# A change to a kernel

A Trainium2 kernel in raw Bass. Each change is traced through the code before it is run; then its result is given, and at the end why.

## The inputs

From the reference program:

~~~python
kernel_name = 'mk_gnn_preln_d2_gnn_r32_00f11a'
~~~

The reference program's inputs, by name, type and shape:

~~~text
x: float32 [3125, 256]
src: int32 [53125]
dst: int32 [53125]
edge_attr_64: float32 [53125, 64]
edge_weight: float32 [53125]
L0_gnn_w1: float32 [64, 256]
L0_gnn_b1: float32 [256]
L0_gnn_w2: float32 [256, 256]
L0_gnn_b2: float32 [256]
L0_gnn_ln_w: float32 [256]
L0_gnn_ln_b: float32 [256]
L0_gnn_wq: float32 [256, 256]
L0_gnn_bq: float32 [256]
L0_gnn_wk: float32 [256, 256]
L0_gnn_bk: float32 [256]
L0_gnn_wv: float32 [256, 256]
L0_gnn_bv: float32 [256]
L0_gnn_wo: float32 [256, 256]
L0_gnn_bo: float32 [256]
L0_gnn_gate: float32 [1]
L1_gnn_W: float32 [256, 256]
L1_gnn_a_l: float32 [1, 4, 64]
L1_gnn_a_r: float32 [1, 4, 64]
~~~

## The kernel

This version passes the check below. Parts that the changes do not touch are left out, as marked.

~~~python
from contextlib import ExitStack
import numpy as np
import concourse.bass as bass
from concourse import mybir
ALU = mybir.AluOpType
ACT = mybir.ActivationFunctionType
AX = mybir.AxisListType
DVE = mybir.EngineType.DVE
PE = mybir.EngineType.PE
ACT_ENGINE = mybir.EngineType.Activation
F32 = mybir.dt.float32
BF16 = mybir.dt.bfloat16
I32 = mybir.dt.int32
P = 128
EPS = 1e-5
BIG = 2.0 ** 100
NEW = 2.0 ** 110
FAR = 2.0 ** 120
SLOPE = 0.2
TINY = 1e-16
AHEAD = 2
class Step:
    def __init__(self, k, u, unroll, total):
        self.k, self.u, self.unroll, self.total = k, u, unroll, total
    def back(self, d):
        return Step(self.k, self.u - d, self.unroll, self.total)
    @property
    def n(self):
        return self.k * self.unroll + self.u
    def real(self):
        return not isinstance(self.k, int) or 0 <= self.n < self.total
    def first(self, count):
        return isinstance(self.k, int) and self.n < count
    def slot(self, ring):
        return self.u % ring
    def turn(self, ring):
        return self.k * (self.unroll // ring) + self.u // ring
def run(eng, total, unroll, lag, body):
    head = min(-(-(lag + max(unroll, 4)) // unroll), total // unroll)
    tail = total // unroll
    def turn(k, steps):
        for u in range(steps):
            body(Step(k, u, unroll, total))
    for k in range(head):
        turn(k, unroll)
    if tail > head:
        with eng.Fori(head, tail) as k:
            turn(k, unroll)
    for k in range(tail, -(-(total + lag) // unroll)):
        turn(k, min(unroll, total + lag - k * unroll))
def gnn_kernel(nc, x, src, dst, edge_attr_64, edge_weight, w1, b1, w2, b2, ln_w, ln_b, wq, bq, wk, bk,
               wv, bv, wo, bo, gate, W, a_l, a_r, out):
    N, H = x.shape
    E, RBF = edge_attr_64.shape
# ... lines 55 to 57 left out
    HE = HD1 + 1
    NT = -(-N // P)
    NLAST = N - (NT - 1) * P
    COLS = 16
    NBLK = -(-E // (P * COLS))
    CC = NBLK * COLS
    REST = E - (NBLK - 1) * P * COLS
    RP, RR = REST // COLS, REST % COLS
    QUADS = CC // 4
    GJ = 2
    GE = GJ * P
    NG = (E + NT * (GE - 1)) // GE
    NG = -(-NG // 4) * 4
    NS = NG * GE
    MINUSED = -(-E // GE)
    REC = H + 4
    KVX = 3 * H
    HR = NH1 * HE
    HP = HR + NH1
    ROW1 = HP + 3 * NH1 // 2
    SKIP = 65536.0
    BG = 4
    NB = NG // BG
    ME = BG + 1
    PARTS = 3 * NH1
    assert NS < SKIP and N < NT * P and QUADS % 8 == 0 and NT % 5 == 0 and NT % 4 == 1
    rec_dram = nc.dram_tensor("sorted_edges", [NS + NT * GE, REC], F32, kind="Internal").ap()
    kvx_dram = nc.dram_tensor("node_kvx", [N, KVX], F32, kind="Internal").ap()
    row1_dram = nc.dram_tensor("node_row1", [N, ROW1], F32, kind="Internal").ap()
    with ExitStack() as ctx:
        def sb(name, shape, dt=F32):
            return ctx.enter_context(nc.sbuf_tensor(name, shape, dt))
        def sem(name):
            return ctx.enter_context(nc.semaphore(name))
        iota1 = sb("iota1", [P, P])
        iota_g = sb("iota_g", [P, NG])
        row_no = sb("row_no", [P, 1])
        ident = sb("ident", [P, P])
        ident_b = sb("ident_b", [P, P], BF16)
        upper = sb("upper", [P, P])
# ... lines 98 to 117 left out
        st6 = sb("st6", [P, NT, 6])
        work = sb("work", [P, NT * CC + NT * CC // 2])
        oh = work[:, NT * CC:].bitcast(BF16).rearrange("p (b c) -> p b c", b=NT)
        rank = work[:, 0:NT * CC].rearrange("p (b c) -> p b c", b=NT)
        acc0 = work[:, 0:NT * H].rearrange("p (t n) -> p t n", t=NT)
        acc1 = work[:, NT * H:NT * (H + NH1 * HE)].rearrange("p (t n) -> p t n", t=NT)
        hl = sb("hl", [P, NT, NH1])
        den = sb("den", [P, NT, NH1])
# ... lines 126 to 130 left out
        gend = sb("gend", [P, NT])
        off = sb("off", [P, NT])
        zg_f = sb("zg_f", [P, 3 * NT])
        zg_i = sb("zg_i", [P, NT], I32)
        gt_f = sb("gt_f", [P, NG])
        gt_i = sb("gt_i", [P, 16 + NG + 24], I32)
        meta_s = sb("meta_s", [P, NG, GJ, 2])
        arena_n = 13056
        arena = sb("arena", [P, arena_n])
        at = [0]
        def carve(n):
            v = arena[:, at[0]:at[0] + n]
            at[0] += n
            assert at[0] <= arena_n, at[0]
            return v
        rbf = carve(2 * COLS * RBF).rearrange("p (s c n) -> p s c n", s=2, c=COLS)
        rbfT = carve(2 * 2 * P).rearrange("p (s c e) -> p s c e", s=2, c=2)
        hidT = carve(2 * 4 * 2 * P).rearrange("p (s m h e) -> p s m h e", s=2, m=2, h=2)
        rows_at = at[0]
        carve(4 * 4 * REC)
        recA = work[:, NT * H:NT * H + 8 * 4 * REC].rearrange("p (s c n) -> p s c n", s=8, c=4)
        src_i = carve(CC).bitcast(I32)
        dst_i = carve(CC).bitcast(I32)
        cut_in = carve(CC)
        part_i = carve(CC).bitcast(I32)
        pos_f = carve(CC)
        zrows = carve(GJ * REC)
        meta_in = carve(4 * CC).rearrange("p (c n) -> p c n", n=4)
        at[0] = rows_at
        kvx_st = carve(4 * KVX).rearrange("p (s n) -> p s n", s=4)
        xnT = carve(2 * H).rearrange("p (s c e) -> p s c e", s=2, c=2)
        ended = carve(2 * NG).rearrange("p (s n) -> p s n", s=2)
        assert at[0] <= rows_at + 4 * 4 * REC
        at[0] = 0
        recB = carve(8 * GJ * REC).rearrange("p (s c n) -> p s c n", s=8, c=GJ)
        kvx_low = carve(4 * GJ * KVX).rearrange("p (s c n) -> p s c n", s=4, c=GJ)
        kvx_high = work[:, NT * H:NT * H + 4 * GJ * KVX].rearrange("p (s c n) -> p s c n", s=4, c=GJ)
        assert 4 * GJ * KVX <= NT * NH1 * HE
        prod = carve(GJ * H).rearrange("p (c n) -> p c n", c=GJ)
        msgP = carve(2 * GJ * H).rearrange("p (s c n) -> p s c n", s=2, c=GJ)
        msgA = carve(2 * GJ * H).rearrange("p (s c n) -> p s c n", s=2, c=GJ)
        at[0] = 0
        aT = carve(2 * H).rearrange("p (s c e) -> p s c e", s=2, c=2)
        h2 = carve(2 * H).rearrange("p (s n) -> p s n", s=2)
        isnan = carve(2 * H).bitcast(I32).rearrange("p (s n) -> p s n", s=2)
        zeros = carve(H)
        row1 = carve(4 * HR).rearrange("p (s n) -> p s n", s=4)
        hrp = carve(NT * (ROW1 - HR)).rearrange("p (t n) -> p t n", t=NT)
        hr_rest = carve(2 * NT * NH1).rearrange("p (s t n) -> p s t n", s=2, t=NT)
        hal = carve(2 * H).rearrange("p (s n) -> p s n", s=2)
        har = carve(2 * H).rearrange("p (s n) -> p s n", s=2)
        at[0] = 0
        row1_g = carve(16 * GJ * ROW1).rearrange("p (s c n) -> p s c n", s=16, c=GJ)
        msg1 = carve(2 * GJ * NH1 * HE).rearrange("p (s c n) -> p s c n", s=2, c=GJ)
        pen = carve(4 * GJ * P // 2).bitcast(BF16).rearrange("p (s n) -> p s n", s=4)
        hrT = carve(4 * GJ * P // 2).bitcast(BF16).rearrange("p (s n) -> p s n", s=4)
        gt_x, gt_y = (work[:, v:v + NB * ME].rearrange("p (b e) -> p b e", e=ME)
                      for v in (NT * (H + HR), NT * (H + HR) + NB * ME))
        apart = carve(NB * ME * ME).rearrange("p (b e f) -> p b e f", b=NB, e=ME)
        hq_flat = hq.rearrange("p t n -> p (t n)")
        oneh1 = hq_flat[:, 0:16 * GJ * P].rearrange("p (s c n) -> p s c n", s=16, c=GJ)
        onehT8 = hq_flat[:, 16 * GJ * P:24 * GJ * P].rearrange("p (s c n) -> p s c n", s=8, c=GJ)
        idxA = sb("idxA", [P, 8, 4], I32)
        idxB = sb("idxB", [P, 8, GJ], I32)
        srcB = sb("srcB", [P, 8, GJ])
        behind = NT * (H + NH1 * HE)
        oneh = work[:, behind:behind + 8 * GJ * P].rearrange("p (s c n) -> p s c n", s=8, c=GJ)
        behind += 8 * GJ * P
        onehT = work[:, behind:behind + 2 * GJ * P].rearrange("p (s c n) -> p s c n", s=2, c=GJ)
        away = sb("away", [P, 2, GJ, P])
        sc = sb("sc", [P, 2, GJ, NH0])
        smax = sb("smax", [P, 2, GJ])
        pe_ = sb("pe_", [P, 2, GJ, NH0])
        psum_ = sb("psum_", [P, 2, GJ])
        prec = sb("prec", [P, GJ])
        attn = sb("attn", [P, GJ, NH0])
        gmx = sb("gmx", [P, 2, NH1, ME])
        seen = sb("seen", [P, NH1, ME, ME])
        mfw = sb("mfw", [P, NH1, ME])
        zz = sb("zz", [P, BG + 1, NH1])
        hmx = sb("hmx", [P, 2, 2, BG + 1, NH1])
        mdiff = sb("mdiff", [P, 2, NH1])
        mscale = sb("mscale", [P, 2, NH1])
        ez = sb("ez", [P, BG * GJ, NH1])
        el = sb("el", [P, BG * GJ, NH1])
        es = sb("es", [P, BG * GJ, NH1])
        em = sb("em", [P, 2, BG * GJ, NH1])
        ew = sb("ew", [P, 2, BG * GJ, NH1])
        idxC = sb("idxC", [P, 4, BG, GJ], I32)
        srcC = sb("srcC", [P, 4, BG, GJ])
        selcol = sb("selcol", [P, NH1])
        sel = sb("sel", [P, NH1, P], BF16)
        ps = ctx.enter_context(nc.psum_tensor("ps", [P, 8, 512], F32))
        tr = (ps[:, 0, 0:2 * P], ps[:, 7, 0:2 * P])
        trh = (ps[0:PARTS, 0, 2 * P:4 * P], ps[0:PARTS, 7, 2 * P:4 * P])
        S = {}
        def s(name):
            if name not in S:
                S[name] = sem(name)
            return S[name]
        block = ctx.enter_context(nc.Block())
        def alone(eng):
            eng.sem_inc(s("waited_" + ("pool" if eng is nc.gpsimd else "dve")), 1)
        def tiles_of(eng, k, lag, count=8):
            _, values = nc.values_load_multi_w_load_instructions(
                gt_i[0:1, bass.ds(k * 8 + (16 - lag), count)], engines=(eng,), min_val=0, max_val=NT - 1,
                skip_runtime_bounds_check_because="the table's values are bounded by the minimum with NT - 1")
            return values
        def tiles16(eng, k, lag, half):
            _, values = nc.values_load_multi_w_load_instructions(
                gt_i[0:1, bass.ds(k * 16 + (16 - lag + 8 * half), 8)], engines=(eng,), min_val=0, max_val=NT - 1,
                skip_runtime_bounds_check_because="the table's values are bounded by the minimum with NT - 1")
            return values
        def rows_in(r):
            return s(f"kvx_in{r}") if r < 8 else s(f"scattered{r - 8}")
        def rows_base(r):
            return 32 * (NG // 8) if r < 8 else 16 * 4 * (QUADS // 8)
        def batch(st):
            return Step(st.k, st.u // BG, 16 // BG, NB)
        def heads_of(rows, st):
            return rows[:, st.slot(4), :].rearrange("p (h d) -> p h d", d=HE)[:, :, 0:HD1]
        def kvx_g(st):
            r = st.slot(8)
            return kvx_low[:, r, :, :] if r < 4 else kvx_high[:, r - 4, :, :]
        def row_bc(v, n):
            return v.partition_broadcast(P)
        @block.sync
        def _(sp):
            def chunks(w):
                return w.rearrange("(c p) n -> p c n", p=P)
# ... lines 261 to 291 left out
            def load_rbf(st):
                if not st.first(2):
                    sp.wait_ge(s("rbf_used"), 4 * st.n - 4)
                sp.dma_start(rbf[:, st.slot(2), :, :],
                             edge_attr_64[bass.ds(st.n * (P * COLS), P * COLS), :].rearrange(
                                 "(p j) n -> p j n", j=COLS)).then_inc(s(f"rbf_in{st.slot(2)}"), 16)
            for i in range(2):
                load_rbf(Step(0, i, 2, NBLK - 1))
            def store_kvx(st):
                i = st.n
                sp.wait_ge(s("xn_ready"), i + 1)
                sp.wait_ge(s("kv_ready"), i + 1)
                rows = NLAST if isinstance(i, int) and i == NT - 1 else P
                sp.dma_start(kvx_dram[bass.ds(i * P, rows), :], kvx_st[0:rows, st.slot(4), :]).then_inc(
                    s(f"kvx_out{st.slot(4)}"), 16)
                g = sp.value_load(zg_i[0:1, bass.ds(i, 1)], min_val=0, max_val=NG + NT - 1)
                sp.dma_start(rec_dram[bass.ds(g * GE, GE), :].rearrange("(p j) n -> p (j n)", j=GJ),
                             zrows[:, :]).then_inc(s("zeroed"), 16)
# ... lines 310 to 321 left out
            for r in range(8):
                sp.wait_ge(s(f"scattered{r}"), 16 * 4 * (QUADS // 8))
            def load_rec(st):
                if not st.first(8):
                    sp.wait_ge(s("msgP_ready"), st.n - 7)
                sp.dma_start(recB[:, st.slot(8), :, :].rearrange("p c n -> p (c n)"),
                             rec_dram[bass.ds(st.n * GE, GE), :].rearrange("(p j) n -> p (j n)", j=GJ)).then_inc(
                                 s(f"rec_in{st.slot(8)}"), 16)
            run(sp, NG, 8, 0, load_rec)
            def store_row1(st):
                i = st.n
                sp.wait_ge(s("row1_ready"), i + 1)
                rows = NLAST if isinstance(i, int) and i == NT - 1 else P
                sp.dma_start(row1_dram[bass.ds(i * P, rows), 0:HR], row1[0:rows, st.slot(4), :]).then_inc(
                    s(f"row1_out{st.slot(4)}"), 16)
            run(sp, NT, 4, 0, lambda st: store_row1(st) if st.real() else None)
            sp.wait_ge(s("hr_parts"), 1)
            sp.dma_start(row1_dram[0:(NT - 1) * P, HR:ROW1].rearrange("(t p) n -> p t n", p=P),
                         hrp[:, 0:NT - 1, :]).then_inc(s("hr_out"), 16)
            sp.dma_start(row1_dram[(NT - 1) * P:N, HR:ROW1], hrp[0:NLAST, NT - 1, :]).then_inc(s("hr_out"), 16)
            for i in range(0, NT - 1, 4):
                sp.wait_ge(s("out_ready"), i + 4)
                sp.dma_start(out[i * P:(i + 4) * P, :].rearrange("(t p) n -> p t n", p=P),
                             xs[:, i:i + 4, :]).then_inc(s("out_stored"), 16)
            sp.wait_ge(s("out_ready"), NT)
            sp.dma_start(out[(NT - 1) * P:N, :], xs[0:NLAST, NT - 1, :]).then_inc(s("out_stored"), 16)
            sp.wait_ge(s("out_stored"), 16 * (NT // 4 + 1))
        @block.gpsimd
        def _(pool):
            pool.memset(src_i[:, :], NT * P + P).then_inc(s("edge_fill"), 1)
            pool.memset(dst_i[:, :], 0).then_inc(s("edge_fill"), 1)
            pool.memset(cut_in[:, :], 0.0).then_inc(s("edge_fill"), 1)
            pool.memset(xs[:, NT - 1, :], 0.0).then_inc(s("x_fill"), 1)
            pool.iota(iota1[:, :], [[1, P]], base=1, channel_multiplier=0,
                      allow_small_or_imprecise_dtypes=True).then_inc(s("iota"), 1)
            pool.iota(row_no[:, :], [[0, 1]], base=1, channel_multiplier=1,
                      allow_small_or_imprecise_dtypes=True).then_inc(s("iota"), 1)
            pool.iota(iota_g[:, :], [[1, NG]], base=0, channel_multiplier=0,
                      allow_small_or_imprecise_dtypes=True).then_inc(s("iota"), 1)
            pool.memset(ones[:, :], 1.0).then_inc(s("const"), 1)
            pool.memset(gt_i[:, :], 0).then_inc(s("gt_fill"), 1)
            pool.memset(zrows[:, :], 0.0).then_inc(s("const"), 1)
            pool.memset(meta_in[:, :, :], 0.0).then_inc(s("const"), 1)
            def residual(st):
                i = st.n
                pool.wait_ge(s("h_ready"), i + 1)
                alone(pool)
                pool.tensor_tensor(xs[:, bass.ds(i, 1), :].rearrange("p a n -> p (a n)"),
                                   xs[:, bass.ds(i, 1), :].rearrange("p a n -> p (a n)"),
                                   hq[:, bass.ds(i, 1), :].rearrange("p a n -> p (a n)"), ALU.add).then_inc(
                                       s("xh"), 1)
            run(pool, NT, 5, 0, residual)
            pool.wait_ge(s("w_in"), 16 * 19)
            def affine(st):
                i = st.n
                xn = kvx_st[:, st.slot(4), 2 * H:3 * H]
                pool.wait_ge(s("xn_norm"), i + 1)
                alone(pool)
                pool.tensor_tensor(xn, xn, lnw_bc[:, :], ALU.mult).then_inc(s("xn_w"), 1)
                pool.wait_ge(s("xn_w"), i + 1)
                alone(pool)
                pool.tensor_tensor(xn, xn, lnb_bc[:, :], ALU.add).then_inc(s("xn_ready"), 1)
            run(pool, NT, 4, 0, lambda st: affine(st) if st.real() else None)
            pool.wait_ge(s("pos_ready"), 1)
            pool.memset(acc0[:, :, :], 0.0).then_inc(s("acc0_zero"), 1)
            pool.wait_ge(s("zeroed"), 16 * (NT + 1))
            def scatter(st):
                st = st.back(2)
                if not st.real():
                    return
                pool.wait_ge(s("idxA_ready"), st.n + 1)
                pool.wait_ge(s("rows_cut"), st.n + 1)
                alone(pool)
                for c in range(4):
                    pool.indirect_dma_start(
                        rec_dram[:, :], bass.IndirectOffsetOnAxis(ap=idxA[:, st.slot(8), c:c + 1], axis=0),
                        recA[:, st.slot(8), c, :], None, bounds_check=NS - 1, oob_is_err=False).then_inc(
                            s(f"scattered{st.slot(8)}"), 16)
            run(pool, QUADS, 8, 2, scatter)
            for r in range(4):
                pool.wait_ge(s(f"kvx_out{r}"), 16 * ((NT - r + 3) // 4))
            for r in range(8):
                pool.wait_ge(s(f"scattered{r}"), 16 * 4 * (QUADS // 8))
            def gather0(st):
                pool.wait_ge(s("idxB_ready"), st.n + 1)
                if not st.first(8):
                    pool.wait_ge(s("msgP_ready"), st.n - 7)
                    pool.wait_ge(s("msgA_ready"), st.n - 7)
                alone(pool)
                for j in range(GJ):
                    pool.indirect_dma_start(
                        kvx_g(st)[:, j, :], None, kvx_dram[:, :],
                        bass.IndirectOffsetOnAxis(ap=idxB[:, st.slot(8), j:j + 1], axis=0)).then_inc(
                            s(f"kvx_in{st.slot(8)}"), 16)
            run(pool, NG, 8, 0, gather0)
            pool.wait_ge(s("msgA_ready"), NG)
            pool.wait_ge(s("msgP_ready"), NG)
            pool.memset(acc1[:, :, :], 0.0).then_inc(s("acc1_zero"), 1)
            pool.memset(gmx[:, :, :, 0:1], -BIG).then_inc(s("acc1_zero"), 1)
            pool.memset(hrT[:, :, :], 0.0).then_inc(s("acc1_zero"), 1)
            pool.wait_ge(s("acc0_done"), NG)
            for r in range(4):
                pool.memset(row1[:, r, :].rearrange("p (h d) -> p h d", d=HE)[:, :, HD1:HE], 1.0).then_inc(
                    s("row1_fill"), 1)
            pool.memset(zeros, 0.0).then_inc(s("row1_fill"), 1)
            def products(st):
                i, r = st.n, st.slot(2)
                if not st.first(2):
                    pool.wait_ge(s("hl_ready"), i - 1)
                pool.wait_ge(s("row1_ready"), i + 1)
                alone(pool)
                pool.tensor_tensor(hal[:, r, :].rearrange("p (h d) -> p h d", d=HD1), heads_of(row1, st),
                                   al_bc[:, :].rearrange("p (h d) -> p h d", d=HD1), ALU.mult).then_inc(s("hal"), 1)
            run(pool, NT, 4, 0, lambda st: products(st) if st.real() else None)
            for r in range(4):
                pool.wait_ge(s(f"row1_out{r}"), 16 * ((NT - r + 3) // 4))
            pool.wait_ge(s("hr_out"), 32)
            def gather1(st):
                if not st.real():
                    return
                if st.u % BG == 0:
                    pool.wait_ge(s("idxC_ready"), batch(st).n + 1)
                if not st.first(16):
                    pool.wait_ge(s("msg1_ready"), st.n - 15)
                alone(pool)
                for j in range(GJ):
                    pool.indirect_dma_start(
                        row1_g[:, st.slot(16), j, :], None, row1_dram[:, :],
                        bass.IndirectOffsetOnAxis(ap=idxC[:, batch(st).slot(4), st.u % BG, j:j + 1], axis=0)).then_inc(
                            rows_in(st.slot(16)), 16)
            run(pool, NG, 16, 0, gather1)
        @block.scalar
        def _(act):
            act.wait_ge(s("var"), 1)
            act.activation(rstd[:, :], rstd[:, :], ACT.Sqrt).then_inc(s("std"), 1)
            act.wait_ge(s("nmr"), 1)
            def relu_h(st):
                i = st.n
                act.activation(hq[:, bass.ds(i, 1), :].rearrange("p a n -> p (a n)"),
                               xs[:, bass.ds(i, 1), :].rearrange("p a n -> p (a n)"), ACT.Relu,
                               bias=nmr[:, bass.ds(i, 1)], scale=rstd[:, bass.ds(i, 1)]).then_inc(s("h_ready"), 1)
# ... lines 463 to 466 left out
            def node0(st):
                b = st.back(2)
                if b.real():
                    act.wait_ge(s("xn_tr"), b.n + 1)
                    if not b.first(2):
                        act.wait_ge(s("qkv_mm"), b.n - 1)
                    act.copy(xnT[:, b.slot(2), :, :], tr[b.slot(2)].rearrange(
                        "p (c e) -> p c e", c=2)).then_inc(s("xnT"), 1)
                if st.real():
                    i, r = st.n, st.slot(4)
                    if not st.first(4):
                        act.wait_ge(s(f"kvx_out{r}"), 16 * st.turn(4))
                    act.activation(kvx_st[:, r, 2 * H:3 * H], hq[:, bass.ds(i, 1), :].rearrange("p a n -> p (a n)"),
                                   ACT.Identity, bias=nmr[:, bass.ds(i, 1)], scale=rstd[:, bass.ds(i, 1)]).then_inc(
# ... lines 481 to 483 left out
            def mlp(st):
                if st.real():
                    if not st.first(8):
                        act.wait_ge(s(f"scattered{st.slot(8)}"), 64 * st.turn(8))
                    act.copy(idxA[:, st.slot(8), :], pos_i[:, bass.ds(st.n * 4, 4)]).then_inc(s("idxA_ready"), 1)
                c = st.back(2)
                st = st.back(1)
# ... lines 491 to 507 left out
            def one_hot_away(st, src_ready, away_ready):
                act.wait_ge(src_ready, st.n + 1)
                for j in range(GJ):
                    act.activation(away[:, st.slot(2), j, :], iota1[:, :], ACT.Abs, bias=srcB[:, st.slot(8), j:j + 1],
                                   scale=-1.0).then_inc(away_ready, 1)
            def one_hot_near(st, away_ready, made, used):
                act.wait_ge(away_ready, 2 * st.n + 2)
                if not st.first(8):
                    act.wait_ge(used, st.n - 7)
                act.activation(oneh[:, st.slot(8), :, :], away[:, st.slot(2), :, :], ACT.Relu, bias=1.0,
                               scale=-1.0).then_inc(made, 1)
            def layer0(f):
                if f.real():
                    r8 = f.slot(8)
                    act.wait_ge(s(f"rec_in{r8}"), 16 * f.turn(8) + 16)
                    if not f.first(8):
                        act.wait_ge(s(f"kvx_in{r8}"), 32 * f.turn(8))
                    act.copy(idxB[:, r8, :], recB[:, r8, :, H + 2]).then_inc(s("idxB_ready"), 1)
                    act.copy(srcB[:, r8, :], recB[:, r8, :, H + 1]).then_inc(s("srcB_ready"), 1)
                    act.copy(meta_s[:, bass.ds(f.n, 1), :, :].rearrange("p a c n -> p (a c) n"),
                             recB[:, r8, :, H + 1:H + 3]).then_inc(s("meta_s"), 1)
                st = f.back(AHEAD)
# ... lines 530 to 543 left out
                if c.real():
# ... lines 545 to 547 left out
                    r = c.slot(2)
                    act.copy(onehT[:, r, :, :], tr[r].rearrange("p (c e) -> p c e", c=GJ)).then_inc(s("onehT0"), 1)
                a = st.back(3)
                if a.real():
# ... lines 552 to 557 left out
            def copy_aT(st):
                act.wait_ge(s("a_tr"), st.n + 1)
                if not st.first(2):
                    act.wait_ge(s("wo_mm"), st.n - 1)
                act.copy(aT[:, st.slot(2), :, :], tr[st.slot(2)].rearrange(
                    "p (c e) -> p c e", c=2)).then_inc(s("aT"), 1)
            run(act, NT, 2, 0, lambda st: copy_aT(st) if st.real() else None)
            act.wait_ge(s("var"), 3)
            act.activation(rstd[:, :], rstd[:, :], ACT.Sqrt).then_inc(s("std"), 1)
            act.wait_ge(s("nmr"), 3)
            def node1(st):
                if st.real():
                    i, r = st.n, st.slot(2)
                    if not st.first(2):
                        act.wait_ge(s("h2_tr"), i - 1)
                    act.activation(h2[:, r, :], xs[:, bass.ds(i, 1), :].rearrange("p a n -> p (a n)"), ACT.Relu,
                                   bias=nmr[:, bass.ds(i, 1)], scale=rstd[:, bass.ds(i, 1)]).then_inc(s("h2"), 1)
                b = st.back(1)
                if b.real():
                    act.wait_ge(s("h2_tr"), b.n + 1)
                    if not b.first(2):
                        act.wait_ge(s("w_mm"), b.n - 1)
                    act.copy(aT[:, b.slot(2), :, :], tr[b.slot(2)].rearrange(
                        "p (c e) -> p c e", c=2)).then_inc(s("h2T"), 1)
                c = st.back(2)
                if c.real():
                    act.wait_ge(s("w_mm"), c.n + 1)
                    if not c.first(4):
                        act.wait_ge(s(f"row1_out{c.slot(4)}"), 16 * c.turn(4))
                        act.wait_ge(s("hl_ready"), c.n - 3)
                    act.copy(heads_of(row1, c), ps[:, 1 + c.slot(2), 0:H].rearrange("p (h d) -> p h d", d=HD1)).then_inc(
                        s("h2c"), 1)
            run(act, NT, 4, 2, node1)
            act.wait_ge(s("meta_s"), NG)
            act.wait_ge(s("row1_ready"), NT)
            act.wait_ge(s("hl_ready"), NT)
            act_tiles = {}
            def indices(f):
                if not f.first(4):
                    act.wait_ge(s("hrT_mm"), BG * f.n - 3 * BG)
                m = meta_s[:, bass.ds(f.n * BG, BG), :, :]
                act.copy(idxC[:, f.slot(4), :, :], m[:, :, :, 1]).then_inc(s("idxC_ready"), 1)
                act.copy(srcC[:, f.slot(4), :, :], m[:, :, :, 0]).then_inc(s("srcC_ready"), 1)
            for i in range(2):
                indices(Step(0, i, 4, NB))
            def layer1(st):
                g, b = st.u % BG, batch(st)
                if g == 0:
                    f = b.back(-2)
                    if f.real():
                        indices(f)
                if st.real():
                    act.wait_ge(s("srcC_ready"), b.n + 1)
                    for j in range(GJ):
                        act.activation(away[:, st.slot(2), j, :], iota1[:, :], ACT.Abs,
                                       bias=srcC[:, b.slot(4), g, j:j + 1], scale=-1.0).then_inc(s("away1"), 1)
                    act.wait_ge(s("away1"), 2 * st.n + 2)
                    if not st.first(16):
                        act.wait_ge(s("agg1_ready"), st.n - 15)
                    act.activation(oneh1[:, st.slot(16), :, :], away[:, st.slot(2), :, :], ACT.Relu, bias=1.0,
                                   scale=-1.0).then_inc(s("oneh1"), 1)
                c = st.back(3)
                if c.real():
                    r = c.slot(2)
                    act.wait_ge(s("hrT_mm"), c.n + 1)
                    if not c.first(4):
                        act.wait_ge(s("hr_mm"), c.n - 3)
                    act.activation(pen[:, c.slot(4), :], tr[r], ACT.Copy, bias=-BIG, scale=BIG).then_inc(s("pen"), 1)
                    if not c.first(8):
                        act.wait_ge(s("hm_half"), 2 * batch(c).n - 2)
                    act.copy(onehT8[:, c.slot(8), :, :], tr[r].rearrange("p (c e) -> p c e", c=GJ)).then_inc(
                        s("onehT1"), 1)
                    act.copy(hrT[0:PARTS, c.slot(4), :], trh[r]).then_inc(s("hrT"), 1)
                if st.u % 8 == 0:
                    act_tiles[6] = tiles16(ACT_ENGINE, st.k, 6, st.u // 8)
                o = st.back(6)
                if o.real():
                    own, ob = hl[:, bass.ds(act_tiles[6][st.u % 8], 1), :], batch(o)
                    if o.u % BG == 0:
                        if not ob.first(2):
                            act.wait_ge(s("hm_half"), 2 * ob.n - 2)
                        act.copy(hmx[:, ob.slot(2), 0, 0:2, :], own.to_broadcast([P, 2, NH1])).then_inc(s("hl_set"), 1)
                    else:
                        act.copy(hmx[:, ob.slot(2), 0, 1 + o.u % BG, :], own.rearrange("p a n -> p (a n)")).then_inc(
                            s("hl_set"), 1)
                e = b.back(3)
                if g == 0 and e.real():
                    r = e.slot(2)
                    act.wait_ge(s("em"), e.n + 1)
                    if not e.first(2):
                        act.wait_ge(s("msg1_ready"), BG * e.n - BG)
                    act.activation(ew[:, r, :, :], em[:, r, :, :], ACT.Exp).then_inc(s("exp1"), 1)
                    act.wait_ge(s("mdiff"), e.n + 1)
                    if not e.first(2):
                        act.wait_ge(s("acc1_scaled"), e.n - 1)
                    act.activation(mscale[:, r, :], mdiff[:, r, :], ACT.Exp).then_inc(s("mscale"), 1)
            run(act, NG, 16, 9, layer1)
        @block.vector
        def _(dve):
            made = [0]
            def link(ins):
                made[0] += 1
                ins.then_inc(s("chain"), 1)
                dve.wait_ge(s("chain"), made[0])
            dve.wait_ge(s("iota"), 3)
            dve.tensor_scalar(ident[:, :], iota1[:, :], row_no[:, 0:1], None, ALU.is_equal).then_inc(s("ident"), 1)
            dve.tensor_scalar(ident_b[:, :], iota1[:, :], row_no[:, 0:1], None, ALU.is_equal).then_inc(s("ident"), 1)
            dve.tensor_scalar(upper[:, :], iota1[:, :], row_no[:, 0:1], None, ALU.is_gt).then_inc(s("ident"), 1)
            dve.wait_ge(s("ident"), 3)
            link(dve.reduce_sum(selcol[:, :], ident[:, 0:PARTS].rearrange("p (a h) -> p h a", h=NH1), axis=AX.X))
            dve.wait_ge(s("const"), 1)
            for h in range(NH1):
                dve.tensor_scalar(sel[:, h, :], ones[:, :], selcol[:, h:h + 1], None, ALU.mult).then_inc(s("sel"), 1)
            def tile(t, i):
                return t[:, bass.ds(i, 1), :].rearrange("p a n -> p (a n)")
            def aggregate(turn):
                dve.wait_ge(s("row_stats"), turn * NT)
                for i in range(NT):
                    ins = dve.bn_aggr(mv[:, i, :], st6[:, i, :])
                link(ins)
            def stats(turn, source, ready):
                def one(st):
                    if ready is not None:
                        dve.wait_ge(ready, st.n + 1)
                    dve.bn_stats(tile(st6, st.n), tile(source, st.n)).then_inc(s("row_stats"), 1)
                run(dve, NT, 5, 0, one)
                aggregate(turn)
            def rstds(n):
                dve.tensor_scalar(rstd[:, :], mv[:, :, 1], EPS, None, ALU.add).then_inc(s("var"), 1)
                dve.wait_ge(s("std"), n)
                link(dve.reciprocal(rstd[:, :], rstd[:, :]))
                dve.scalar_tensor_tensor(nmr[:, :], mv[:, :, 0], -1.0, rstd[:, :], ALU.mult, ALU.mult).then_inc(
                    s("nmr"), 1)
                dve.wait_ge(s("nmr"), n)
# ... lines 692 to 742 left out
            def slots(c):
                part = rank[:, :, bass.ds(c * COLS, COLS)]
                yield dve.tensor_tensor(part, part, off[:, :].unsqueeze(2).to_broadcast([P, NT, COLS]),
                                        ALU.add).then_inc(s("slot_steps"), 1)
                dve.wait_ge(s("slot_steps"), 2 * c + 1)
                yield dve.tensor_tensor(part, part, oh[:, :, bass.ds(c * COLS, COLS)], ALU.mult).then_inc(
                    s("slot_steps"), 1)
                dve.wait_ge(s("slot_steps"), 2 * c + 2)
                yield dve.reduce_sum(pos_f[:, bass.ds(c * COLS, COLS)], part.rearrange("p b c -> p c b"),
                                     axis=AX.X).then_inc(s("slots"), 1)
            def node0(st):
                i, r = st.n, st.slot(2)
                steps = slots(i)
                next(steps)
                dve.wait_ge(s("qkv_mm"), i + 1)
                dve.tensor_tensor(kvx_st[:, st.slot(4), 0:2 * H], ps[:, 1 + r, :], bqkv[:, 0:2 * H],
                                  ALU.add).then_inc(s("kv_ready"), 1)
                next(steps)
                dve.wait_ge(s("xh"), i + 1)
                dve.tensor_tensor(tile(hq, i), ps[:, 3 + r, 0:H], bqkv[:, 2 * H:3 * H], ALU.add).then_inc(
                    s("q_ready"), 1)
                next(steps)
# ... lines 765 to 771 left out
            def mlp(st):
                if st.real():
                    r = st.slot(2)
                    dve.wait_ge(s("rbf_used"), st.n + 1)
                    if not st.first(2):
                        dve.wait_ge(s("hid_mm"), st.n - 1)
                    dve.tensor_copy(rbfT[:, r, :, :], tr[r].rearrange(
                        "p (c e) -> p c e", c=2)).then_inc(s("rbfT"), 1)
                st = st.back(2)
                if st.real():
                    r = st.slot(8)
                    if not st.first(8):
                        dve.wait_ge(s(f"scattered{r}"), 64 * st.turn(8))
                    dve.tensor_copy(recA[:, r, :, H:REC], meta_in[:, bass.ds(st.n * 4, 4), :]).then_inc(
                        s("metaA_ready"), 1)
# ... lines 787 to 799 left out
            def heads(v):
                return v.rearrange("p c (h d) -> p c h d", d=HD0)
            tiles = {}
            def layer0(st):
                a, b, c = st.back(3), st.back(4), st.back(6)
                if a.real():
                    ra, na = a.slot(2), a.n
                    dve.wait_ge(s("qe_ready"), na + 1)
                    dve.wait_ge(s(f"kvx_in{a.slot(8)}"), 32 * a.turn(8) + 32)
                    dve.tensor_tensor(prod[:, :, :], ps[:, 1 + ra, :].rearrange("p (c n) -> p c n", c=GJ),
                                      kvx_g(a)[:, :, 0:H], ALU.mult).then_inc(s("qk"), 1)
# ... lines 811 to 847 left out
            def node1(st):
                if st.real():
                    i = st.n
                    dve.wait_ge(s("wo_mm"), i + 1)
                    dve.tensor_tensor(tile(xs, i), tile(xs, i), ps[:, 1 + st.slot(2), 0:H], ALU.add).then_inc(s("x1"), 1)
                st = st.back(1)
                if st.real():
                    dve.wait_ge(s("x1"), st.n + 1)
                    dve.bn_stats(tile(st6, st.n), tile(xs, st.n)).then_inc(s("row_stats"), 1)
# ... lines 857 to 908 left out
            def top(b, last):
# ... lines 910 to 917 left out
                dve.wait_ge(s("hl_set"), last.n + 1)
                dve.tensor_tensor(zz[:, :, :], mfw[:, :, :].rearrange("p h e -> p e h"), hmx[:, r, 0, :, :],
                                  ALU.add).then_inc(s("zz"), 1)
                dve.tensor_copy(gmx[:, 1 - r, :, 0], mfw[:, :, BG]).then_inc(s("carry"), 1)
                if not b.first(2):
                    dve.wait_ge(s("hm_half"), 2 * b.n - 2)
                dve.wait_ge(s("zz"), b.n + 1)
                dve.scalar_tensor_tensor(hmx[:, r, 1, :, :], zz[:, :, :], SLOPE, zz[:, :, :], ALU.mult,
                                         ALU.max).then_inc(s("hm_ready"), 1)
                if not b.first(2):
                    dve.wait_ge(s("mscale"), b.n - 1)
                dve.wait_ge(s("carry"), b.n + 1)
                dve.wait_ge(s("hm_ready"), b.n + 1)
                dve.tensor_tensor(mdiff[:, r, :], hmx[:, r, 1, 0, :], hmx[:, r, 1, 1, :], ALU.subtract).then_inc(
                    s("mdiff"), 1)
            def layer1(st):
                g, b = st.u % BG, batch(st)
                if st.u == 0:
                    tiles[8] = tiles16(DVE, st.k, 9, 0)
                c = st.back(9)
                if c.real():
# ... lines 939 to 941 left out
                    if c.u % BG == 0:
                        k = batch(c)
                        dve.wait_ge(s("mscale"), k.n + 1)
                        dve.tensor_tensor(acc.rearrange("p (h d) -> p h d", d=HE),
# ... lines 946 to 961 left out
                if g == 2 and e.real():
                    q, r = e.slot(4), e.slot(2)
                    hme = ps[:, 6, 0:BG * GJ * 2 * NH1].rearrange("p (c n) -> p c n", n=2 * NH1)
                    rows = row1_g[:, BG * q:BG * q + BG, :, :].rearrange("p s c n -> p (s c) n")
                    dve.wait_ge(s("hm_half"), 2 * e.n + 2)
                    dve.tensor_tensor(ez[:, :, :], hme[:, :, 0:NH1], rows[:, :, HR:HP], ALU.add).then_inc(s("ez"), 1)
                    dve.wait_ge(s("ez"), e.n + 1)
# ... lines 969 to 978 left out
                if m.real():
                    gm = m.u % BG
                    if gm == 0:
                        dve.wait_ge(s("exp1"), batch(m).n + 1)
                    if not m.first(2):
                        dve.wait_ge(s("agg1_ready"), m.n - 1)
                    dve.tensor_tensor(msg1[:, m.slot(2), :, :].rearrange("p c (h d) -> p c h d", d=HE),
                                      row1_g[:, m.slot(16), :, 0:HR].rearrange("p c (h d) -> p c h d", d=HE),
                                      ew[:, batch(m).slot(2), GJ * gm:GJ * gm + GJ, :].unsqueeze(3).to_broadcast(
                                          [P, GJ, NH1, HE]), ALU.mult).then_inc(s("msg1_ready"), 1)
                if g == BG - 1 and st.real():
# ... lines 990 to 995 left out
            def finish(st):
                i = st.n
                for h in range(NH1):
                    cols = slice(h * HD1, (h + 1) * HD1)
                    ins = dve.scalar_tensor_tensor(tile(xs, i)[:, cols], tile(acc1, i)[:, h * HE:h * HE + HD1],
                                                   tile(den, i)[:, h:h + 1], tile(xs, i)[:, cols], ALU.mult, ALU.add)
                ins.then_inc(s("out_ready"), 1)
            run(dve, NT, 5, 0, finish)
        @block.tensor
        def _(pe):
            def transposes(r, a, b, done):
                pe.transpose(tr[r][:, 0:P], a, ident[:, :])
                pe.transpose(tr[r][:, P:2 * P], b, ident[:, :]).then_inc(done, 1)
            pe.wait_ge(s("ident"), 3)
            pe.wait_ge(s("cnt_ready"), 1)
            pe.wait_ge(s("const"), 3)
# ... lines 1012 to 1082 left out
            def one_hot_T(st, made, copied, done):
                n, r, r8 = st.n, st.slot(2), st.slot(8)
                pe.wait_ge(made, n + 1)
                if not st.first(2):
                    pe.wait_ge(copied, n - 1)
                transposes(r, oneh[:, r8, 0, :], oneh[:, r8, 1, :], done)
# ... lines 1089 to 1099 left out
                        pe.wait_ge(s("acc0_done"), n - 1)
                    for j in range(GJ):
                        pe.matmul(ps[:, 3 + r, 0:H], oneh[:, r8, j, :], msgP[:, r, j, :], start=j == 0, stop=False)
                    pe.wait_ge(s("msgA_ready"), n + 1)
                    for j in range(GJ):
                        ins = pe.matmul(ps[:, 3 + r, 0:H], oneh[:, r8, j, :], msgA[:, r, j, :], start=False,
                                        stop=j == GJ - 1)
                    ins.then_inc(s("agg0_ready"), 1)
                b = st.back(2)
                if b.real():
                    n, r = b.n, b.slot(2)
                    t = q_tiles[2][st.u]
                    pe.wait_ge(s("onehT0"), n + 1)
                    if not b.first(2):
                        pe.wait_ge(s("qk"), n - 1)
                    for j in range(GJ):
                        ins = pe.matmul(ps[:, 1 + r, j * H:(j + 1) * H], onehT[:, r, j, :],
                                        hq[:, bass.ds(t, 1), :].rearrange("p a n -> p (a n)"), start=True, stop=True)
                    ins.then_inc(s("qe_ready"), 1)
            q_tiles = {}
            run(pe, NG, 8, 7, layer0)
            pe.wait_ge(s("acc0_done"), NG)
            def proj(src_of, tr_ready, copied, tr_done, w, mm_done, bank_free):
                def body(st):
                    if st.real():
                        i, r = st.n, st.slot(2)
                        if tr_ready is not None:
                            pe.wait_ge(tr_ready, i + 1)
                        if not st.first(2):
                            pe.wait_ge(copied, i - 1)
                        v = src_of(st)
                        transposes(r, v[0], v[1], tr_done)
                    st = st.back(1)
                    if st.real():
                        i, r = st.n, st.slot(2)
                        pe.wait_ge(copied, i + 1)
                        if not st.first(2):
                            pe.wait_ge(bank_free, i - 1)
                        for c in range(2):
                            ins = pe.matmul(ps[:, 1 + r, 0:H], aT[:, r, c, :], w[:, c, :], start=c == 0,
                                            stop=c == 1)
                        ins.then_inc(mm_done, 1)
                return body
            def h2_of(st):
                return h2[:, st.slot(2), 0:P], h2[:, st.slot(2), P:2 * P]
            def transpose_acc(st):
                i = st.n
                return acc0[:, i, 0:P], acc0[:, i, P:2 * P]
            body = proj(transpose_acc, None, s("aT"), s("a_tr"), wo_sb, s("wo_mm"), s("x1"))
            for i in range(NT + 1):
                body(Step(i // 2, i % 2, 2, NT))
            pe.wait_ge(s("x1"), NT)
            run(pe, NT, 4, 1, proj(h2_of, s("h2"), s("h2T"), s("h2_tr"), W_sb, s("w_mm"), s("h2c")))
            pe.wait_ge(s("h2c"), NT)
            pe.wait_ge(s("sel"), NH1)
            def layer1(st):
                if st.real():
                    n, r, r16 = st.n, st.slot(2), st.slot(16)
                    pe.wait_ge(s("oneh1"), n + 1)
                    if not st.first(2):
                        pe.wait_ge(s("hrT"), n - 1)
                    transposes(r, oneh1[:, r16, 0, :], oneh1[:, r16, 1, :], s("oneh_tr1"))
                    pe.wait_ge(rows_in(r16), rows_base(r16) + 32 * st.turn(16) + 32)
                    for j in range(GJ):
                        ins = pe.matmul(trh[r][:, j * P:(j + 1) * P], row1_g[:, r16, j, HP:ROW1].bitcast(BF16),
                                        ident_b[:, :], start=True, stop=True)
                    ins.then_inc(s("hrT_mm"), 1)
                b = st.back(3)
                e = batch(b).back(1)
                if b.real():
                    n, r4, bank = b.n, b.slot(4), 1 + 2 * b.slot(2)
                    pe.wait_ge(s("pen"), n + 1)
                    pe.wait_ge(s("hrT"), n + 1)
                    if not b.first(2):
                        pe.wait_ge(s("gmax"), n - 1)
                    for half in range(2):
                        pe.matmul(ps[:, bank + half, :].rearrange("p (h e) -> p h e", h=2), ident_b[:, :],
                                  pen[:, r4, :].unsqueeze(1).to_broadcast([P, 2, GJ * P]), start=True, stop=False)
                        for h in range(2):
                            ins = pe.matmul(ps[:, bank + half, h * GJ * P:(h + 1) * GJ * P],
                                            sel[:, 2 * half + h, :], hrT[:, r4, :],
                                            start=False, stop=h == 1)
                    ins.then_inc(s("hr_mm"), 1)
                if b.u % BG in (1, 2) and e.real():
                    pe.wait_ge(s("onehT1"), BG * e.n + BG)
                    pe.wait_ge(s("hm_ready"), e.n + 1)
                    if not e.first(1):
                        pe.wait_ge(s("es"), e.n)
                    for g in range(BG // 2 * (b.u % BG - 1), BG // 2 * (b.u % BG)):
                        for j in range(GJ):
                            at_c = (g * GJ + j) * 2 * NH1
                            ins = pe.matmul(ps[:, 6, at_c:at_c + 2 * NH1],
                                            onehT8[:, (BG * e.u + g) % 8, j, :], hmx[:, e.slot(2), :, 1 + g, :],
                                            start=True, stop=True)
                    ins.then_inc(s("hm_half"), 1)
                d = st.back(12)
                if d.real():
                    n, r, r16 = d.n, d.slot(2), d.slot(16)
                    pe.wait_ge(s("msg1_ready"), n + 1)
                    if not d.first(1):
                        pe.wait_ge(s("acc1_done"), n)
                    for j in range(GJ):
                        ins = pe.matmul(ps[:, 5, 0:NH1 * HE], oneh1[:, r16, j, :], msg1[:, r, j, :],
                                        start=j == 0, stop=j == GJ - 1)
                    ins.then_inc(s("agg1_ready"), 1)
            run(pe, NG, 16, 12, layer1)
def run8(eng, total, body):
    for u in range(8):
        body(0, u)
    with eng.Fori(1, total // 8 - 1) as k:
        for u in range(8):
            body(k, u)
    for t in range(total // 8 * 8 - 8, total + 2):
        body(t // 8, t % 8)
_INS = ["x", "src", "dst", "edge_attr_64", "edge_weight", "L0_gnn_w1", "L0_gnn_b1", "L0_gnn_w2", "L0_gnn_b2",
        "L0_gnn_ln_w", "L0_gnn_ln_b", "L0_gnn_wq", "L0_gnn_bq", "L0_gnn_wk", "L0_gnn_bk", "L0_gnn_wv",
        "L0_gnn_bv", "L0_gnn_wo", "L0_gnn_bo", "L0_gnn_gate", "L1_gnn_W", "L1_gnn_a_l", "L1_gnn_a_r"]
def kernel(**inputs):
    import concourse.bacc as _bacc
    from concourse.bass_utils import run_bass_kernel_spmd as _run
    nc = _bacc.Bacc("TRN2", target_bir_lowering=False, num_devices=1)
    arrays, args = {}, []
    for name in _INS:
        a = np.ascontiguousarray(inputs[name])
        arrays[f"in_{name}"] = a
        args.append(nc.dram_tensor(f"in_{name}", a.shape, mybir.dt.from_np(a.dtype), kind="ExternalInput").ap())
    shape = inputs["x"].shape
    o = nc.dram_tensor("out_0", shape, F32, kind="ExternalOutput").ap()
    gnn_kernel(nc, *args, o)
    r = _run(nc, [arrays], core_ids=[0])
    return r.results[0]["out_0"]
~~~

## The check

Each version is built for the chip and then run in the instruction-level simulator with its race detector on. The run must end, and the outputs must be finite and agree with the reference within bounds. A version can fail by a data race, a semaphore race, a deadlock, NaN or inf, wrong values, a read of memory that it has not written, or a refusal by the build. The simulator fills memory that was never written with NaN and refuses most reads of bytes that still belong to an earlier tile.

## Change 1, to the kernel above

~~~diff
--- before.py
+++ after.py
@@ -392,7 +392,12 @@
                 pool.wait_ge(s("idxA_ready"), st.n + 1)
                 pool.wait_ge(s("rows_cut"), st.n + 1)
                 alone(pool)
+                before = st.back(1)
                 for c in range(4):
+                    if c >= 2:
+                        pool.wait_ge(s(f"scattered{st.slot(8)}"), 64 * st.turn(8) + 16 * (c - 1))
+                    elif not st.first(1):
+                        pool.wait_ge(s(f"scattered{before.slot(8)}"), 64 * before.turn(8) + 48 + 16 * c)
                     pool.indirect_dma_start(
                         rec_dram[:, :], bass.IndirectOffsetOnAxis(ap=idxA[:, st.slot(8), c:c + 1], axis=0),
                         recA[:, st.slot(8), c, :], None, bounds_check=NS - 1, oob_is_err=False).then_inc(
~~~

### Trace

1. The diff has one hunk, in `scatter` on the pool queue. It adds `before = st.back(1)` and, inside `for c in range(4)`, a wait ahead of each indirect DMA: for c = 2 and 3 on this step's `scattered{slot}` at `64 * turn + 16 * (c - 1)`; for c = 0 and 1 of every step but the first on the previous step's semaphore at `64 * turn + 48 + 16 * c`. Buffers, indices, shapes and increments stay as they were.

2. Are the step numbers sound? `run(pool, QUADS, 8, 2, scatter)` calls with u = 0..7, and `st.back(2)` gives u = -2..5. The first real step is k=0, u=0: slot 0, turn 0, n=0. `st.first(1)` is true there, so `before` (n=-1) is never waited on. In the loop at u=-2, slot is 6 and turn is k-1; `before` has u=-3, slot 5, turn k-1. At u=0, slot is 0 and turn k; `before` has u=-1, slot 7, turn k-1. With symbolic k, `first` is False and the wait is emitted. The tail uses integers and `first` is False again. Numbering closes.

3. Can the waits deadlock? Step n, c=2 needs 64t+16, and c=0 and c=1 of the same step, already issued, supply 32. Then c=3 needs 64t+32, with three DMAs issued. Step n+1, c=0 needs 64t+48 and c=1 needs 64t+64, both within the 64 that step n issued. Each wait looks only backwards in the pool's own stream. The semaphore is raised only by these four DMAs per turn until layer 1, where `rows_base` accounts for the total. No cycle exists.

4. Does anything lose its ordering? The older waits on `idxA_ready` and `rows_cut` stay ahead of the loop, and the consumers `act.wait_ge(s(f"scattered{st.slot(8)}"), 64 * st.turn(8))` and the vector one still ask for whole turns. `idxA` and `recA` reuse is unaffected; added waits only delay. Part of `mlp` is left out, but its printed waits are full multiples of 64.

5. Which increments can meet the wait at c=2? At slot 0, turn 0, the pool issues c=0, then c=1 with no wait between them (n=0 takes neither branch). Both carry `.then_inc(s("scattered0"), 16)`. The c=2 wait is for 16 while 32 are on their way. The Trainium skill's DMA page says a DMA's 16 is made of +1 writes from engines that finish independently, and that two DMAs in flight on one semaphore can fill the count together before the first has landed. So 16 may be all of c=0, all of c=1, or a mixture.

6. Does queue order rescue this? Both come from the pool, but the same page says that DMAs through the same engine and queue are not ordered in completion, and that one semaphore per in-flight slot is needed. Nothing in the hunk orders c=0's increment before c=1's: the only wait after c=0 and before c=1 at n=1 is on `scattered0`, not on `scattered1`.

7. A middle trip, slot 3, turn 2: at c=2 the base is 128 and is settled, since `rows_cut`/`idxA_ready` rest on an earlier wait for 128. The wait for 144 can be met by c=0 or c=1. At c=3, 160 is asked with 176 possible. At the next step's c=0, 176 is asked with 192 possible. Only the c=1 wait at 192 is exact. So three of the four new waits are ambiguous, on every step.

8. How do the untouched lines compare? `rec_in{slot}`, `rbf_in{slot}` and `kvx_out{slot}` have a semaphore per slot; `kvx_in` waits for both gathers, 32 at once; `zeroed`, `hr_out` and `out_stored` are waited at totals. No printed wait there stops at a partial count with two DMAs outstanding, so these waits are of a new kind.

9. Is there data harm? No data depends on the partial waits: they only throttle, and the later reads of `rec_dram` follow `scattered{r}` at its full total. Values therefore should stay right and no data race opens.

10. Ranked: the ambiguous wait at `64 * turn + 16 * (c - 1)`, met first at n=0, c=2 and on every schedule, is a semaphore race by the check's rule. No other fault stands. The forecast is a failure reported on `scattered0`, unless the detector takes pool DMA completions as ordered.

Verdict before the run: it fails with a semaphore race (chance of passing: 14 in 100).

### Result

The version failed with a semaphore race.

~~~text
SemaphoreRace: Pool (I-748) waits for semaphore $117 scattered0 >= 16, which can be met by Pool (I-742) (incremented it to 16) and also by Pool (I-745) (incremented it to 32): on hardware the wait may pass after either.
~~~

## Trying a fix

Step 5 found it: Pool I-742 and I-745 are c=0 and c=1, and I-748 is the c=2 wait, 64 * 0 + 16. Step 7's other two partial counts share the slip. Here each wait can ask for everything issued on its semaphore, which pairwise waits supply without touching the consumers.

~~~diff
--- before.py
+++ after.py
@@ -395,8 +395,8 @@
                 before = st.back(1)
                 for c in range(4):
-                    if c >= 2:
-                        pool.wait_ge(s(f"scattered{st.slot(8)}"), 64 * st.turn(8) + 16 * (c - 1))
-                    elif not st.first(1):
-                        pool.wait_ge(s(f"scattered{before.slot(8)}"), 64 * before.turn(8) + 48 + 16 * c)
+                    if c == 2:
+                        pool.wait_ge(s(f"scattered{st.slot(8)}"), 64 * st.turn(8) + 32)
+                    elif c == 0 and not st.first(1):
+                        pool.wait_ge(s(f"scattered{before.slot(8)}"), 64 * before.turn(8) + 64)
                     pool.indirect_dma_start(
                         rec_dram[:, :], bass.IndirectOffsetOnAxis(ap=idxA[:, st.slot(8), c:c + 1], axis=0),
~~~

At c=2 exactly 32 of the turn have been issued, and at the next step's c=0 exactly 64, so no subset can meet either wait. Later increments follow the waits in the pool's own stream. At most two scatters stay in flight, the cap of the change. Both waits look backwards, so no deadlock is expected. The remaining risk is a wait placed after `alone(pool)`, directly ahead of an indirect DMA. Chance of passing: 90 in 100.

The patched version passed the check.

The run confirms that the two exact waits pass the check; the patched version was not run on a chip. The patch cures the fault and enforces the cap of two scatters in flight at which the change aimed. The change as written did not hold that cap, since a mixture of engine completions from two scatters could meet its wait while both were unfinished. Asking for everything issued is stricter than the rule: an uncounted increment that is ordered after the counted ones would also be safe. It gives up the rolling window: c=2 now waits for c=1 as well as c=0, and the next step's c=0 waits for both c=2 and c=3. The order of `alone(pool)` and the waits caused no failure.

## Why change 1 failed

The rule that decides is the check's: a wait must not be met by different sets of completions. It rests on what the Trainium skill's DMA page states about engines that finish independently. Before the change, the printed waits on `scattered{r}` asked for whole turns of 64, for the total, or, through `rows_in` in layer 1, for the total plus whole pairs of gathers at 32 each, so none stopped inside a group of DMAs in flight together.

On a chip the wait would hold back less than it appears to. No printed read relies on it: reuse of `idxA` and `recA` waits for `64 * st.turn(8)`, and `rec_dram` is read after the total. By the code, only the checker objects; a chip run is not run.

The trace in hindsight. The forecast was right. Step 5 decided it, and step 6 closed the escape through queue order.

Step 7 is false in "three of the four new waits are ambiguous, on every step": at n=0 only the c=2 and c=3 waits are emitted, and both are ambiguous; three of four holds from n=1 on. Its sums 144, 160, 176 and 192 recount correctly.

Step 10's doubt, "unless the detector takes pool DMA completions as ordered", is settled by the message for I-742 and I-745: it does not take their increments of `scattered0` as ordered. Step 9's finding that values stay right was not tested on the failing version; the patched version's values passed. Step 4 rested partly on left-out lines of `mlp` and said so.

To carry over. When a throttle adds waits between DMAs that increment one semaphore, compare each wait's value with all the increments that may reach it. An increment that the wait does not count is safe if it is ordered after the wait, or after the increments that the wait counts; if it is ordered after neither, different completions can meet the wait.
